# A change to a kernel

A Trainium2 kernel in raw Bass. Each change is traced through the code before it is run; then its result is given, and at the end why.

## The inputs

From the reference program:

~~~python
kernel_name = 'mk_adaln_d1_jaxref_r8_2598e1'
~~~

The reference program's inputs, by name, type and shape:

~~~text
L0_attn_x: float32 [16, 256, 256]
L0_attn_w0: float32 [2, 128, 128]
L0_attn_w1: float32 [2, 128, 128]
L0_attn_w2: float32 [2, 128, 128]
L0_attn_W_qkv: float32 [256, 768]
L0_attn_W_lr: float32 [256, 6]
L0_attn_b_lr: float32 [6]
L0_attn_W_proj: float32 [256, 256]
L0_attn_onorm_w: float32 [128]
L0_ffn_gate_w: float32 [64, 256]
L0_ffn_w_gate: float32 [64, 176, 256]
L0_ffn_w_up: float32 [64, 176, 256]
L0_ffn_w_down: float32 [64, 256, 176]
L0_ffn_sh_gate: float32 [352, 256]
L0_ffn_sh_up: float32 [352, 256]
L0_ffn_sh_down: float32 [256, 352]
L0_c: float32 [16, 256]
L0_wmod: float32 [256, 1536]
~~~

## The kernel

This version passes the check below. Parts that the changes do not touch are left out, as marked.

~~~python
from contextlib import ExitStack
import numpy as np
import concourse.bass as bass
from concourse import mybir
F32 = mybir.dt.float32
BF16 = mybir.dt.bfloat16
I32 = mybir.dt.int32
ACT = mybir.ActivationFunctionType
ALU = mybir.AluOpType
AX_X = mybir.AxisListType.X
P = 128
B, L, D = 16, 256, 256
H, HD = 2, 128
KD = D // P
N = B * L
UPB = L // P
NLR = 3 * H
CH = 64
NC = L // CH
BG = 4
NG = B // BG
E, TOPK = 64, 6
F, FS = 176, 352
# ... lines 24 to 29 stand in the diff
BIG = float(1 << 17)
class PhaseSems:
    def __init__(self, nc):
        self.nc, self.taken = nc, []
    def __enter__(self):
        return self
    def take(self, name):
        self.taken.append(self.nc.alloc_semaphore(name))
        return self.taken[-1]
    def __exit__(self, *failed):
        if not failed[0]:
            self.nc.clear_and_free_semaphores(self.taken)
            self.nc.all_engine_barrier()
class Sig:
    def __init__(self, sems, name, per, step=1, ahead=False):
        self.sem = sems.take(name)
        self.per, self.step, self.off = per, step, per if ahead else 0
    def prefill(self, eng):
        eng.sem_inc(self.sem, self.off * self.step)
    def at(self, it, j):
        return (it * self.per + (self.off + j)) * self.step
    def before(self, it, j):
        return (it * self.per + (self.off - self.per + j)) * self.step
def make_identity(nc, pool, ident, done, value=1.0):
    pool.memset(ident, 0.0).then_inc(done, 1)
    pool.wait_ge(done, 1)
    pool.affine_select(out=ident, in_=ident, compare_op=ALU.not_equal, fill=value, base=0,
                       pattern=[[-1, P]], channel_multiplier=1).then_inc(done, 1)
def phase_modulation(nc, T):
    with ExitStack() as ctx:
        sems = ctx.enter_context(PhaseSems(nc))
        def sb(name, shape, dt=F32):
            return ctx.enter_context(nc.sbuf_tensor("m_" + name, shape, dt))
        def sem(name):
            return sems.take(name)
# ... lines 65 to 97 left out
            def step(ins):
                ins.then_inc(dve_done, 1)
                n[0] += 1
                v.wait_ge(dve_done, n[0])
# ... lines 102 to 117 left out
def phase_qkv(nc, T):
    with ExitStack() as ctx:
        sems = ctx.enter_context(PhaseSems(nc))
        def sb(name, shape, dt=F32):
            return ctx.enter_context(nc.sbuf_tensor("q_" + name, shape, dt))
        def ps(name, shape, dt=F32):
            return ctx.enter_context(nc.psum_tensor("q_" + name, shape, dt))
        def sig(name, per, step=1, ahead=False):
            return Sig(sems, "q_" + name, per, step, ahead)
        ident = sb("ident", [P, P])
# ... lines 128 to 138 left out
        hT = sb("hT", [P, UPB, KD, P])
        ex = sb("ex", [P, UPB, 3 * D])
# ... lines 141 to 149 left out
        psH = ps("psH", [P, UPB, KD, P])
        psQ = ps("psQ", [P, UPB, 1024])
        psT = ps("psT", [P, 1024])
        wload = sems.take("q_wload")
        id_done = sems.take("q_ident")
        consts = sems.take("q_consts")
        carrier = sems.take("q_carrier")
# ... lines 157 to 162 left out
        h1 = sig("h1", 1)
        hd = sig("h", 1)
# ... lines 165 to 179 left out
        freed = sig("freed", 1, ahead=True)
# ... lines 181 to 183 left out
        def _(sp):
            def load(b):
                sp.dma_start(x[:, :, :], xv[bass.ds(b, 1), :, :, :].rearrange("b p u d -> (b p) u d")).then_inc(x_in.sem, 16)
                for j, dst in ((1, scale1), (0, shift)):
                    src = T["mod"][bass.ds(b, 1), j, :].broadcast_to([P, D])
                    sp.dma_start(dst[:, :], src).then_inc(x_in.sem, 16)
# ... lines 190 to 194 left out
            with sp.Fori(0, B) as it:
                sp.wait_ge(xnd.sem, xnd.at(it, 2))
                sp.sem_inc(carrier, 1)
                sp.wait_ge(hd.sem, hd.at(it, 1))
                sp.sem_inc(carrier, 1)
                load((it + 1) % B)
                for u in range(UPB):
                    row = it * L + u * P
                    sp.wait_ge(qkd.sem, qkd.at(it, u + 1))
                    sp.dma_start(T["kv"][bass.ds(row, P), :], y[:, u, D:3 * D]).then_inc(out.sem, 16)
                    sp.wait_ge(zd.sem, zd.at(it, u + 1))
                    sp.dma_start(T["zlr"][bass.ds(row, P), :], zl[:, u, :]).then_inc(out.sem, 16)
                    sp.wait_ge(tTd.sem, tTd.at(it, u + 1))
                    sp.sem_inc(carrier, 1)
# ... lines 209 to 211 left out
                sp.sem_inc(freed.sem, 1)
            sp.wait_ge(x_in.sem, x_in.at(B, 3))
        @block.gpsimd
        def _(pool):
# ... lines 216 to 220 left out
            with pool.Fori(0, B) as it:
                pool.wait_ge(ag.sem, ag.at(it, 2))
                pool.tensor_tensor(rstd[:, :], aggr[:, :, 1], eps[:, 0:UPB], ALU.add).then_inc(lv.sem, 1)
# ... lines 224 to 326 left out
def phase_rates(nc, T):
    with ExitStack() as ctx:
        sems = ctx.enter_context(PhaseSems(nc))
# ... lines 330 to 354 left out
def phase_fast_weights(nc, T):
# ... lines 356 to 358 left out
    with ExitStack() as ctx:
        sems = ctx.enter_context(PhaseSems(nc))
        def sb(name, shape, dt=F32):
            return ctx.enter_context(nc.sbuf_tensor("f_" + name, shape, dt))
        def sig(name, per, step=1, ahead=False):
            return Sig(sems, "f_" + name, per, step, ahead)
# ... lines 365 to 379 left out
        sg = sb("sg", [P, 2, D])
# ... lines 381 to 385 left out
        X = sb("X", [P, LOTS, Q, P], BF16)
# ... lines 387 to 414 left out
        firstsq, cleared = (sems.take("f_" + n) for n in ("firstsq", "cleared"))
        carrier = sems.take("f_carrier")
# ... lines 417 to 421 left out
        sgd = sig("sg", 1)
# ... lines 423 to 429 left out
        xd = sig("x", LOTS)
# ... lines 431 to 473 left out
        ofree = sig("ofree", 1, ahead=True)
# ... lines 475 to 520 left out
        def _(pe):
# ... lines 522 to 543 left out
            with pe.Fori(0, NG) as g:
                with pe.Fori(0, NC) as c:
# ... lines 546 to 589 left out
                    def poly(stage, m, a, ready, before, mine, done):
                        pe.wait_ge(ready.sem, ready.at(it, m + 1))
                        free_bank(it, m, before, mine)
                        dst = bank(stage, m)
# ... lines 594 to 765 left out
        def _(pool):
# ... lines 767 to 769 left out
            for n, (dst, value) in enumerate(((identb, 1.0), (identf, 1.0), (bc_hi, hi), (bc_lo, lo))):
                pool.memset(dst[:, :], 0.0).then_inc(cleared, 1)
                pool.wait_ge(cleared, n + 1)
                pool.affine_select(out=dst[:, :], in_=dst[:, :], compare_op=ALU.not_equal, fill=value, base=0,
                                   pattern=[[-1, P]], channel_multiplier=1).then_inc(consts, 1)
# ... lines 775 to 801 left out
def phase_project(nc, T):
    with ExitStack() as ctx:
        sems = ctx.enter_context(PhaseSems(nc))
        def sb(name, shape, dt=F32):
            return ctx.enter_context(nc.sbuf_tensor("p_" + name, shape, dt))
        def ps(name, shape, dt=F32):
            return ctx.enter_context(nc.psum_tensor("p_" + name, shape, dt))
        def sig(name, per, step=1, ahead=False):
            return Sig(sems, "p_" + name, per, step, ahead)
        KS = 3
        TAIL = FS - 2 * P
        ident = sb("ident", [P, P])
# ... lines 814 to 840 left out
        sgm = sb("sgm", [P, UPB, FS])
# ... lines 842 to 849 left out
        psD = ps("psD", [P, 512])
        wload, id_done, consts, scaled, carrier = (sems.take("p_" + n) for n in (
# ... lines 852 to 869 left out
        hd = sig("h", 1)
        htp = sig("htp", 1)
        htd = sig("ht", 1, ahead=True)
        gup = sig("gup", 2, ahead=True)
        lgd = sig("lg", 2)
        sgd = sig("sg", 2)
# ... lines 876 to 879 left out
        dp = sig("dp", 2)
        shd = sig("sh", 2, ahead=True)
        out = sig("out", 4, 16)
        freed = sig("freed", 1, ahead=True)
# ... lines 884 to 887 left out
        def _(sp):
            def load(b):
# ... lines 890 to 892 left out
                for j, dst in ((2, ga), (4, scale1), (3, shift)):
                    sp.dma_start(dst[:, :], T["mod"][bass.ds(b, 1), j, :].broadcast_to([P, D])).then_inc(in1.sem, 16)
            load(0)
            for dst, src in ((wproj, T["wproj"]), (wgate, T["gateT"]), (wsh[:, :, 0:FS], T["sgT"]), (wsh[:, :, FS:], T["suT"])):
                dst = dst if dst.shape[-1] == FS else dst[:, :, :]
                sp.dma_start(dst, src.rearrange("(k p) n -> p k n", p=P)).then_inc(wload, 16)
            sp.dma_start(wdn[:, 0:2, :], T["sdT"][0:2 * P, :].rearrange("(k p) n -> p k n", p=P)).then_inc(wload, 16)
            sp.dma_start(wdn[0:TAIL, 2, :], T["sdT"][2 * P:FS, :]).then_inc(wload, 16)
            sp.dma_start(onorm[:, :], T["onorm"].rearrange("(p a) -> p a", a=1)).then_inc(wload, 16)
            freed.prefill(sp)
            with sp.Fori(0, B) as it:
                sp.wait_ge(hd.sem, hd.at(it, 1))
                sp.sem_inc(carrier, 1)
# ... lines 906 to 909 left out
                sp.sem_inc(carrier, 1)
                sp.dma_start(rows("logits", it), lg[:, :, :]).then_inc(out.sem, 16)
                sp.wait_ge(shd.sem, shd.at(it, 2))
                sp.sem_inc(carrier, 1)
                sp.dma_start(rows("sh", it), sh[:, :, :]).then_inc(out.sem, 16)
                sp.wait_ge(out.sem, out.at(it, 4))
                sp.sem_inc(freed.sem, 1)
            sp.wait_ge(in1.sem, in1.at(B, 5))
        @block.gpsimd
        def _(pool):
# ... lines 920 to 924 left out
            with pool.Fori(0, B) as it:
                pool.wait_ge(ossd.sem, ossd.at(it, 1))
                pool.tensor_tensor(ors[:, :], oss[:, :], epsr[:, :], ALU.add).then_inc(or1.sem, 1)
# ... lines 928 to 930 left out
                pool.wait_ge(freed.sem, freed.before(it, 1))
                pool.tensor_tensor(x1[:, :, :], pg[:, :, :], x[:, :, :], ALU.add).then_inc(x1d.sem, 1)
                pool.wait_ge(ag.sem, ag.at(it, 2))
                pool.tensor_tensor(rstd[:, :], aggr[:, :, 1], eps[:, 0:UPB], ALU.add).then_inc(rs1.sem, 1)
# ... lines 935 to 940 left out
                pool.tensor_tensor(h2[:, :, :], xn[:, :, :], shift[:, :].unsqueeze(1).broadcast_to([P, UPB, D]),
                                   ALU.add).then_inc(hd.sem, 1)
        @block.tensor
        def _(pe):
# ... lines 945 to 947 left out
            pe.wait_ge(id_done, 2)
            pe.wait_ge(wload, 112)
            pe.wait_ge(scaled, 2)
            with pe.Fori(0, B) as it:
                pe.wait_ge(ond.sem, ond.at(it, 1))
                pe.wait_ge(htd.sem, htd.before(it, 1))
# ... lines 954 to 962 left out
                pe.wait_ge(hd.sem, hd.at(it, 1))
# ... lines 964 to 967 left out
                pe.wait_ge(htd.sem, htd.at(it, 1))
                for u in range(UPB):
# ... lines 970 to 976 left out
                    mm.then_inc(gup.sem, 1)
                for u in range(UPB):
# ... lines 979 to 989 left out
                    mm.then_inc(dp.sem, 1)
        @block.scalar
        def _(act):
# ... lines 993 to 996 left out
            with act.Fori(0, B) as it:
                act.wait_ge(otp.sem, otp.at(it, 1))
                act.activation(onT[:, :, :, :].rearrange("p u k t -> p (u k t)"),
                               psA[:, :, :, :].rearrange("p u k t -> p (u k t)"), ACT.Copy).then_inc(otd.sem, 1)
                act.wait_ge(htp.sem, htp.at(it, 1))
                act.wait_ge(gup.sem, gup.before(it, 2))
                act.activation(h2T[:, :, :, :].rearrange("p u k t -> p (u k t)"),
                               psA[:, :, :, :].rearrange("p u k t -> p (u k t)"), ACT.Copy).then_inc(htd.sem, 1)
                for u in range(UPB):
                    act.wait_ge(gup.sem, gup.at(it, u + 1))
                    act.activation(sgm[:, u, :], psG[:, 0:FS], ACT.Sigmoid).then_inc(sgd.sem, 1)
                for u in range(UPB):
                    act.wait_ge(hstp.sem, hstp.at(it, u + 1))
                    act.activation(hsT[:, u, 0:2, :].rearrange("p k t -> p (k t)"), psT[:, 0:2 * P], ACT.Copy)
                    act.activation(hsT[0:TAIL, u, 2, :], psT[0:TAIL, 2 * P:3 * P], ACT.Copy).then_inc(hstd.sem, 1)
                    act.wait_ge(dp.sem, dp.at(it, u + 1))
                    if u == 0:
                        act.wait_ge(freed.sem, freed.before(it, 1))
                    act.activation(sh[:, u, :], psD[:, 0:D], ACT.Copy).then_inc(shd.sem, 1)
        @block.vector
        def _(v):
# ... lines 1018 to 1022 left out
            with v.Fori(0, B) as it:
# ... lines 1024 to 1026 left out
                v.tensor_reduce(oss[:, :], osq[:, :, :].rearrange("p u (h d) -> p (u h) d", d=HD), AX_X, ALU.add).then_inc(ossd.sem, 1)
# ... lines 1028 to 1038 left out
                for u in range(UPB):
                    v.wait_ge(st.sem, st.at(it, u + 1))
                    v.sem_inc(carrier, 1)
                    v.bn_aggr(aggr[:, u, :], stats[:, u, :]).then_inc(ag.sem, 1)
                v.wait_ge(rs.sem, rs.at(it, 1))
                for u in range(UPB):
                    v.tensor_scalar(xn[:, u, :], x1[:, u, :], aggr[:, u, 0:1], rstd[:, u:u + 1],
                                    ALU.subtract, ALU.mult).then_inc(xnd.sem, 1)
                for u in range(UPB):
                    v.wait_ge(gup.sem, gup.at(it, u + 1))
                    if u == 0:
                        v.wait_ge(freed.sem, freed.before(it, 1))
                    v.tensor_copy(lg[:, u, :], psU[:, FS:FS + E]).then_inc(lgd.sem, 1)
                    v.wait_ge(sgd.sem, sgd.at(it, u + 1))
                    v.tensor_tensor(sgm[:, u, :], psG[:, 0:FS], sgm[:, u, :], ALU.mult).then_inc(h1d.sem, 1)
# ... lines 1054 to 1060 stand in the diff
        def sb(name, shape, dt=F32):
            return ctx.enter_context(nc.sbuf_tensor("t_" + name, shape, dt))
        lg = sb("lg", [P, TT, E])
        mx = sb("mx", [P, TT])
        p = sb("p", [P, TT, EP])
        rep = sb("rep", [P, TT, EP])
        top = sb("top", [P, TT, 8])
        tot = sb("tot", [P, TT])
        den = sb("den", [P, TT])
        M = sb("M", [P, TT, E])
        Mb = sb("Mb", [P, TT, E], BF16)
        Mc = sb("Mc", [P, TT, E], BF16)
        low = sb("low", [P, P], BF16)
        ones = sb("ones", [P, P], BF16)
        pos = sb("pos", [P, TT, E])
        ebase = sb("ebase", [P, E])
        wgt = sb("wgt", [P, TT, E])
        over = sb("over", [P, TT, E])
        key = sb("key", [P, TT, E])
        keys = sb("keys", [P, TT, 8])
# ... lines 1081 to 1094 stand in the diff
        def _(sp):
            sp.dma_start(lg[:, :, :], T["logits"].rearrange("(t p) e -> p t e", p=P)).then_inc(s_in, 16)
# ... lines 1097 to 1103 stand in the diff
            n = [0]
            def step(ins, name=None):
                ins.then_inc(s_v, 1)
                n[0] += 1
                if name:
                    marks[name] = n[0]
            def settle():
                v.wait_ge(s_v, n[0])
            v.memset(p[:, :, E:EP], -1.0)
            v.memset(Mc[:, 0, :], 0.0)
            step(v.memset(ones[:, :], 1.0))
            v.wait_ge(s_in, 16)
            step(v.tensor_reduce(mx[:, :], lg[:, :, :], AX_X, ALU.max))
            settle()
            step(v.tensor_tensor(lg[:, :, :], lg[:, :, :], mx[:, :].unsqueeze(2).broadcast_to([P, TT, E]), ALU.subtract), "sub")
            v.wait_ge(s_exp, 1)
            step(v.tensor_reduce(tot[:, :], p[:, :, 0:E], AX_X, ALU.add))
# ... lines 1121 to 1123 left out
            step(v.memset(top[:, :, TOPK:8], -1.0))
            step(v.tensor_reduce(den[:, :], top[:, :, 0:TOPK], AX_X, ALU.add))
            settle()
            for t in range(TT):
                step(v.match_replace(rep[:, t, :], top[:, t, :], p[:, t, :], -2.0))
            step(v.scalar_tensor_tensor(out=den[:, :], in0=tot[:, :], scalar=1e-20, in1=den[:, :], op0=ALU.mult, op1=ALU.add))
            settle()
            step(v.reciprocal(den[:, :], den[:, :]))
            step(v.tensor_scalar(M[:, :, :], rep[:, :, 0:E], -1.5, None, ALU.is_lt))
            settle()
            step(v.tensor_copy(Mb[:, :, :], M[:, :, :]))
            step(v.tensor_tensor(wgt[:, :, :], p[:, :, 0:E], M[:, :, :], ALU.mult))
            settle()
            step(v.tensor_tensor(wgt[:, :, :], wgt[:, :, :], den[:, :].unsqueeze(2).broadcast_to([P, TT, E]), ALU.mult))
            for t in range(1, TT):
                step(v.tensor_tensor(Mc[:, t, :], Mc[:, t - 1, :], Mb[:, t - 1, :], ALU.add))
                settle()
# ... lines 1141 to 1149 stand in the diff
            step(v.tensor_tensor(key[:, :, :], key[:, :, :], over[:, :, :], ALU.add))
            step(v.tensor_tensor(wgt[:, :, :], wgt[:, :, :], hit[:, :, :], ALU.mult))
            settle()
            step(v.tensor_tensor(key[:, :, :], key[:, :, :], M[:, :, :], ALU.mult))
            settle()
            for t in range(TT):
                step(v.max(keys[:, t, :], key[:, t, :]))
            settle()
            step(v.tensor_scalar(dest[:, :, :], keys[:, :, :], -1.0, None, ALU.add), "dest")
            for k in range(TOPK):
                step(v.tensor_tensor(hit[:, :, :], key[:, :, :], keys[:, :, k:k + 1].broadcast_to([P, TT, E]), ALU.is_equal))
                settle()
                step(v.tensor_tensor(hit[:, :, :], hit[:, :, :], wgt[:, :, :], ALU.mult))
                settle()
                step(v.tensor_reduce(wk[:, k, :], hit[:, :, :], AX_X, ALU.add))
# ... lines 1165 to 1170 stand in the diff
            act.preload_act_table_set("exp_and_others")
            act.wait_ge(s_v, marks["sub"])
            act.activation(p[:, :, 0:E], lg[:, :, :], ACT.Exp).then_inc(s_exp, 1)
        @block.tensor
        def _(pe):
            pe.wait_ge(s_low, 3)
            pe.wait_ge(s_v, marks["masks"])
            for c in range(4):
# ... lines 1179 to 1194 stand in the diff
            pool.memset(low[:, :], 1.0).then_inc(s_low, 1)
            pool.wait_ge(s_low, 2)
            pool.affine_select(out=low[:, :], in_=low[:, :], compare_op=ALU.is_gt, fill=0.0, base=0,
                               pattern=[[1, P]], channel_multiplier=-1).then_inc(s_low, 1)
            make_identity(nc, pool, ident[:, :], s_id)
            pool.wait_ge(s_pad, 16)
            pool.wait_ge(s_v, marks["dest"])
            for t in range(TT):
# ... lines 1203 to 1278 stand in the diff
            pool.memset(zero[:, :], 0).then_inc(cleared, 1)
# ... lines 1280 to 1382 stand in the diff
        def sb(name, shape, dt=F32):
            return ctx.enter_context(nc.sbuf_tensor("c_" + name, shape, dt))
        def sig(name, per, step=1, ahead=False):
            return Sig(sems, "c_" + name, per, step, ahead)
        idx = sb("idx", [P, UPB, 8], I32)
        zero = sb("zero", [P, 8], I32)
        g = [sb(f"g{i}", [P, TOPK, D]) for i in range(UPB)]
        x1 = sb("x1", [P, UPB, D])
        sh = sb("sh", [P, UPB, D])
        gb = sb("gb", [P, D])
        acc = sb("acc", [P, UPB, D])
        y = sb("y", [P, UPB, D])
        cleared, carrier = (sems.take("c_" + n) for n in ("cleared", "carrier"))
        l_in = sig("in", 3, 16)
        idxd = sig("idx", UPB)
        gi = [sig(f"gi{u}", TOPK, 16) for u in range(UPB)]
        accd = [sig(f"acc{u}", TOPK, ahead=True) for u in range(UPB)]
# ... lines 1400 to 1402 left out
        ofree = sig("ofree", 1, ahead=True)
# ... lines 1404 to 1407 left out
        def _(sp):
            ofree.prefill(sp)
            with sp.Fori(0, B) as it:
                sp.wait_ge(yd.sem, yd.before(it, 1))
                sp.sem_inc(carrier, 1)
                sp.dma_start(x1[:, :, :], rows("x1", it)).then_inc(l_in.sem, 16)
                sp.dma_start(sh[:, :, :], rows("sh", it)).then_inc(l_in.sem, 16)
                sp.dma_start(gb[:, :], T["mod"][bass.ds(it, 1), 5, :].broadcast_to([P, D])).then_inc(l_in.sem, 16)
                sp.wait_ge(yd.sem, yd.at(it, 1))
                sp.sem_inc(carrier, 1)
# ... lines 1418 to 1420 left out
                sp.sem_inc(ofree.sem, 1)
        @block.gpsimd
        def _(pool):
            pool.memset(zero[:, :], 0).then_inc(cleared, 1)
            for u in range(UPB):
                pool.memset(g[u][:, :, :], 0.0).then_inc(cleared, 1)
            pool.wait_ge(cleared, UPB + 1)
            with pool.Fori(0, B) as it:
                for u in range(UPB):
                    pool.wait_ge(accd[u].sem, accd[u].before(it, TOPK))
                    pool.tensor_tensor(idx[:, u, :], dest[:, bass.ds(it * UPB + u, 1), :].rearrange("p a b -> p (a b)"),
                                       zero[:, :], ALU.add).then_inc(idxd.sem, 1)
                    pool.wait_ge(idxd.sem, idxd.at(it, u + 1))
                    pool.sem_inc(carrier, 1)
# ... lines 1435 to 1441 stand in the diff
                accd[u].prefill(v)
            yd.prefill(v)
            with v.Fori(0, B) as it:
                v.wait_ge(l_in.sem, l_in.at(it, 3))
                v.wait_ge(yd.sem, yd.before(it, 1))
                for u in range(UPB):
                    v.wait_ge(gi[u].sem, gi[u].at(it, TOPK))
                for k in range(TOPK):
                    for u in range(UPB):
                        w = wk[:, k, bass.ds(it * UPB + u, 1)]
                        if k:
                            v.wait_ge(accd[u].sem, accd[u].at(it, k))
                        v.scalar_tensor_tensor(out=acc[:, u, :], in0=g[u][:, k, :], scalar=w,
                                               in1=(acc if k else sh)[:, u, :], op0=ALU.mult, op1=ALU.add).then_inc(accd[u].sem, 1)
                for u in range(UPB):
                    v.wait_ge(accd[u].sem, accd[u].at(it, TOPK))
                v.tensor_tensor(acc[:, :, :], acc[:, :, :], gb[:, :].unsqueeze(1).broadcast_to([P, UPB, D]), ALU.mult).then_inc(m1.sem, 1)
                v.wait_ge(m1.sem, m1.at(it, 1))
                v.wait_ge(ofree.sem, ofree.before(it, 1))
                v.tensor_tensor(y[:, :, :], acc[:, :, :], x1[:, :, :], ALU.add).then_inc(yd.sem, 1)
SCRATCH_KIND = "Internal"
# ... lines 1463 to 1469 stand in the diff
    phase_rates(nc, T)
    phase_fast_weights(nc, T)
    phase_project(nc, T)
# ... lines 1473 to 1481 stand in the diff
        ("wqkv", "L0_attn_W_qkv", None), ("wlr", "L0_attn_W_lr", None), ("blr", "L0_attn_b_lr", None),
        ("wproj", "L0_attn_W_proj", None), ("onorm", "L0_attn_onorm_w", None),
        ("gateT", "L0_ffn_gate_w", (1, 0)), ("wgT", "L0_ffn_w_gate", (0, 2, 1)), ("wuT", "L0_ffn_w_up", (0, 2, 1)),
        ("wdT", "L0_ffn_w_down", (0, 2, 1)), ("sgT", "L0_ffn_sh_gate", (1, 0)), ("suT", "L0_ffn_sh_up", (1, 0)),
        ("sdT", "L0_ffn_sh_down", (1, 0)), ("cT", "L0_c", (1, 0)), ("wmod", "L0_wmod", None)]
def kernel(**inputs):
    import numpy as _np
    import concourse.bacc as _bacc
    from concourse import mybir as _mybir
    from concourse.bass_utils import run_bass_kernel_spmd as _run
    nc = _bacc.Bacc("TRN2", target_bir_lowering=False, num_devices=1)
    arrays, tensors = {}, {}
    for key, name, perm in _INS:
        a = _np.asarray(inputs[name])
        a = _np.ascontiguousarray(a if perm is None else _np.transpose(a, perm))
        arrays[f"in_{key}"] = a
        tensors[key] = nc.dram_tensor(f"in_{key}", a.shape, _mybir.dt.from_np(a.dtype), kind="ExternalInput").ap()
    for key, shape in scratch_shapes().items():
        tensors[key] = nc.dram_tensor(f"scratch_{key}", shape, F32, kind=SCRATCH_KIND).ap()
    tensors["out"] = nc.dram_tensor("out_0_dram", (B, L, D), F32, kind="ExternalOutput").ap()
# ... lines 1502 to 1504 left out
~~~

## The check

Each version is built for the chip and then run in the instruction-level simulator with its race detector on. The run must end, and the outputs must be finite and agree with the reference within bounds. A version can fail by a data race, a semaphore race, a deadlock, NaN or inf, wrong values, a read of memory that it has not written, or a refusal by the build. The simulator fills memory that was never written with NaN and refuses most reads of bytes that still belong to an earlier tile.

## Change 1, to the kernel above

~~~diff
--- before.py
+++ after.py
@@ -24,6 +24,9 @@
 CAP = 2 * ((N * TOPK + E - 1) // E)
 CT = CAP // P
 TT = N // P
+NT = -(-((N * TOPK + E * (P - 1)) // P) // P) * P
+WRING = 8
+TILES_AHEAD = 8
 ACT_SET = "sigmoid_and_others"
 BASE_LR_INV = float(np.log(np.expm1(0.01)))
 NS_A, NS_B, NS_C = 3.4375, -4.78125, 2.03125
@@ -1054,7 +1057,7 @@
                     v.wait_ge(h1d.sem, h1d.at(it, u + 1))
                     v.wait_ge(hstp.sem, hstp.before(it, u + 1))
                     v.tensor_tensor(hs[:, u, :], psU[:, 0:FS], sgm[:, u, :], ALU.mult).then_inc(hsd.sem, 1)
-def phase_route(nc, T, dest, wk, slots):
+def phase_route(nc, T, dest, wk, slots, need, freed):
     EP = E + 2
     with ExitStack() as ctx:
         sems = ctx.enter_context(PhaseSems(nc))
@@ -1081,14 +1084,22 @@
         hit = sb("hit", [P, TT, E])
         wkf = sb("wkf", [P, TOPK, TT])
         tokid = sb("tokid", [P, TT])
-        pad = sb("pad", [P, E * CT])
-        tab = sb("tab", [P, 3, P])
+        cnt = sb("cnt", [P, E])
+        ntile = sb("ntile", [P, E])
+        end = sb("end", [P, 2, E])
+        tcol = sb("tcol", [P, NT // P])
+        ended = sb("ended", [P, NT // P, E])
+        texp = sb("texp", [P, NT // P])
+        pad = sb("pad", [P, NT])
+        tab = sb("tab", [P, NT // P, P])
         ident = sb("ident", [P, P])
         psC = ctx.enter_context(nc.psum_tensor("t_psC", [P, 4, 512], F32))
-        psI = ctx.enter_context(nc.psum_tensor("t_psI", [P, 3 * P], F32))
+        psI = ctx.enter_context(nc.psum_tensor("t_psI", [P, NT], F32))
+        psE = ctx.enter_context(nc.psum_tensor("t_psE", [P, 512], F32))
         s_in, s_v, s_exp, s_cnt, s_pool, s_id, s_pad, s_scat, s_tab, s_tp, s_low = (
             sems.take("t_" + n) for n in (
                 "in", "v", "exp", "cnt", "pool", "id", "pad", "scat", "tab", "tp", "low"))
+        s_need = sems.take("t_need")
         block = ctx.enter_context(nc.Block())
         marks = {}
         @block.sync
@@ -1097,7 +1108,7 @@
             sp.wait_ge(s_pool, 1)
             sp.dma_start(T["table"].rearrange("(p n) a -> p (n a)", p=P), pad[:, :]).then_inc(s_pad, 16)
             sp.wait_ge(s_scat, 16 * TT * TOPK)
-            sp.dma_start(tab[:, :, :], T["table"].rearrange("(c p n) a -> p c (n a)", c=3, p=P)).then_inc(s_tab, 16)
+            sp.dma_start(tab[:, :, :], T["table"].rearrange("(c p n) a -> p c (n a)", c=NT // P, p=P)).then_inc(s_tab, 16)
             sp.wait_ge(s_tab, 16)
         @block.vector
         def _(v):
@@ -1141,9 +1152,34 @@
             marks["masks"] = n[0]
             v.wait_ge(s_cnt, 1)
             step(v.tensor_copy(pos[:, :, :].rearrange("p t e -> p (t e)"), psC[:, :, :].rearrange("p c n -> p (c n)")))
+            step(v.tensor_copy(cnt[:, :], psE[:, 0:E]))
             settle()
+            step(v.tensor_scalar(ntile[:, :], cnt[:, :], 0.0, None, ALU.is_gt))
+            for c in range(1, CT):
+                settle()
+                step(v.scalar_tensor_tensor(out=ntile[:, :], in0=cnt[:, :], scalar=float(c * P), in1=ntile[:, :],
+                                            op0=ALU.is_gt, op1=ALU.add))
+            settle()
+            step(v.tensor_copy(end[:, 0, :], ntile[:, :]))
+            settle()
+            a, reach = 0, 1
+            while reach < E:
+                step(v.tensor_copy(end[:, 1 - a, 0:reach], end[:, a, 0:reach]))
+                step(v.tensor_tensor(end[:, 1 - a, reach:], end[:, a, reach:], end[:, a, 0:E - reach], ALU.add))
+                settle()
+                a, reach = 1 - a, 2 * reach
+            step(v.tensor_tensor(ebase[:, :], end[:, a, :], ntile[:, :], ALU.subtract))
+            step(v.memset(freed[:, 0:WRING], TILES_AHEAD))
+            step(v.tensor_scalar(freed[:, WRING:E], end[0:1, a, 0:E - WRING], float(TILES_AHEAD), None, ALU.add))
+            v.wait_ge(s_pool, 2)
+            for c in range(NT // P):
+                step(v.tensor_scalar(ended[:, c, :], end[:, a, :], tcol[:, c:c + 1], None, ALU.is_le))
+            settle()
+            step(v.tensor_scalar(ebase[:, :], ebase[:, :], float(P), 1.0, ALU.mult, ALU.add))
+            step(v.tensor_reduce(texp[:, :], ended[:, :, :], AX_X, ALU.add))
+            settle()
+            step(v.tensor_scalar(texp[:, :], texp[:, :], float(E - 1), 1.0, ALU.min, ALU.add), "texp")
             step(v.tensor_scalar(over[:, :, :], pos[:, :, :], float(CAP), BIG, ALU.is_ge, ALU.mult))
-            v.wait_ge(s_pool, 2)
             step(v.tensor_tensor(key[:, :, :], pos[:, :, :], ebase[:, :].unsqueeze(1).broadcast_to([P, TT, E]), ALU.add))
             step(v.tensor_scalar(hit[:, :, :], pos[:, :, :], float(CAP), None, ALU.is_lt))
             settle()
@@ -1165,6 +1201,8 @@
                 settle()
             v.wait_ge(s_tp, 1)
             step(v.tensor_copy(slots[:, :], psI[:, :]))
+            v.wait_ge(s_need, 1)
+            step(v.tensor_copy(need[:, :], psE[0:1, P:P + NT]))
             settle()
         @block.scalar
         def _(act):
@@ -1179,16 +1217,21 @@
                 tiles = slice(8 * c, 8 * c + 8)
                 pe.matmul(psC[:, c, :], low[:, :], Mb[:, tiles, :].rearrange("p t e -> p (t e)"), start=True, stop=False)
                 mm = pe.matmul(psC[:, c, :], ones[:, :], Mc[:, tiles, :].rearrange("p t e -> p (t e)"), start=False, stop=True)
-            mm.then_inc(s_cnt, 1)
+            pe.matmul(psE[:, 0:E], ones[:, :], Mb[:, TT - 1, :], start=True, stop=False)
+            pe.matmul(psE[:, 0:E], ones[:, :], Mc[:, TT - 1, :], start=False, stop=True).then_inc(s_cnt, 1)
+            pe.wait_ge(s_id, 2)
+            pe.wait_ge(s_v, marks["texp"])
+            for c in range(NT // P):
+                mm = pe.matmul(psE[0:1, (c + 1) * P:(c + 2) * P], texp[:, c:c + 1], ident[:, :], start=True, stop=True)
+            mm.then_inc(s_need, 1)
             pe.wait_ge(s_tab, 16)
-            pe.wait_ge(s_id, 2)
-            for c in range(3):
+            for c in range(NT // P):
                 mm = pe.transpose(psI[:, c * P:(c + 1) * P], tab[:, c, :], ident[:, :])
             mm.then_inc(s_tp, 1)
         @block.gpsimd
         def _(pool):
             pool.memset(pad[:, :], float(2 * N)).then_inc(s_pool, 1)
-            pool.iota(ebase[:, :], pattern=[[CAP, E]], base=1, channel_multiplier=0,
+            pool.iota(tcol[:, :], pattern=[[P, NT // P]], base=0, channel_multiplier=1,
                       allow_small_or_imprecise_dtypes=True).then_inc(s_pool, 1)
             pool.iota(tokid[:, :], pattern=[[P, TT]], base=0, channel_multiplier=1,
                       allow_small_or_imprecise_dtypes=True).then_inc(s_low, 1)
@@ -1203,76 +1246,72 @@
                 for k in range(TOPK):
                     pool.indirect_dma_start(out=T["table"], out_offset=bass.IndirectOffsetOnAxis(dest[:, t, k:k + 1], 0),
                                             in_=tokid[:, t:t + 1], in_offset=None,
-                                            bounds_check=E * CAP - 1, oob_is_err=False).then_inc(s_scat, 16)
-def phase_experts(nc, T, slots):
-    NE = 2
-    TI = NE * CT
+                                            bounds_check=NT * P - 1, oob_is_err=False).then_inc(s_scat, 16)
+def phase_experts(nc, T, slots, need, freed):
+    NB = WRING
+    TI = 8
     TAIL = F - P
-    GB = 4
+    GB = 8
+    OB = 4
+    NI = NT // TI
     with ExitStack() as ctx:
         sems = ctx.enter_context(PhaseSems(nc))
         def sb(name, shape, dt=F32):
             return ctx.enter_context(nc.sbuf_tensor("e_" + name, shape, dt))
         def ps(name, shape, dt=F32):
             return ctx.enter_context(nc.psum_tensor("e_" + name, shape, dt))
-        def sig(name, per, step=1, ahead=False):
-            return Sig(sems, "e_" + name, per, step, ahead)
         ident = sb("ident", [P, P])
-        wgu = sb("wgu", [P, NE, KD, 2 * F])
-        wd = sb("wd", [P, NE, 2, D])
+        wgu = sb("wgu", [P, NB, KD, 2 * F])
+        wd = sb("wd", [P, NB, 2, D])
         xg = [sb(f"xg{i}", [P, D]) for i in range(GB)]
         idx = sb("idx", [P, TI], I32)
-        zero = sb("zero", [P, CT], I32)
+        zero = sb("zero", [P, TI // 2], I32)
         xT = sb("xT", [P, 2, KD, P])
         sgm = sb("sgm", [P, 2, F])
         hh = sb("hh", [P, 2, F])
         hT = sb("hT", [P, 2, 2, P])
-        eo = sb("eo", [P, 4, D])
+        eo = sb("eo", [P, OB, D])
         psX = ps("psX", [P, 2, 512])
         psGU = ps("psGU", [P, 2, 512])
         psH = ps("psH", [P, 2, 512])
         psD = ps("psD", [P, 2, 512])
-        id_done, cleared, carrier = (sems.take("e_" + n) for n in ("ident", "cleared", "carrier"))
-        w_in = [sig(f"w_in{i}", 4, 16) for i in range(NE)]
-        gi = [sig(f"gi{i}", TI // GB, 16) for i in range(GB)]
-        idxd = sig("idx", NE)
-        xp = sig("xp", TI, ahead=True)
-        xd = sig("x", TI, ahead=True)
-        gup = sig("gup", TI, ahead=True)
-        sgd = sig("sg", TI)
-        h1 = sig("h1", TI)
-        hd = sig("h", TI, ahead=True)
-        hp = sig("hp", TI, ahead=True)
-        htd = sig("ht", TI, ahead=True)
-        dp = sig("dp", TI, ahead=True)
-        eod = sig("eo", TI, ahead=True)
-        out = [sig(f"out{i}", TI // 4, 16) for i in range(4)]
-        ofree = sig("ofree", TI, ahead=True)
+        id_done, cleared, carrier, a_carrier, w_in, ready = (sems.take("e_" + n) for n in (
+            "ident", "cleared", "carrier", "a_carrier", "w_in", "ready"))
+        gi = [sems.take(f"e_gi{i}") for i in range(GB)]
+        out = [sems.take(f"e_out{i}") for i in range(OB)]
+        idxd = sems.take("e_idx")
+        xp, xd, gup, sgd, h1, hd, hp, htd, dp, eod = (sems.take("e_" + n) for n in (
+            "xp", "x", "gup", "sg", "h1", "h", "hp", "ht", "dp", "eo"))
         block = ctx.enter_context(nc.Block())
         eov = T["eo"].rearrange("(r p) n -> r p n", p=P)
+        def thru(n):
+            return TILES_AHEAD + 1 + n
+        def steps(eng, step, after):
+            for n in range(TI):
+                step(n, n % TI)
+            with eng.Fori(1, NI) as it:
+                for j in range(TI):
+                    step(it * TI + j, j)
+            for n in range(NT, NT + after):
+                step(n, n % TI)
+        def real(n, lag):
+            return not isinstance(n, int) or 0 <= n - lag < NT
         @block.sync
         def _(sp):
-            ofree.prefill(sp)
-            with sp.Fori(0, E // NE) as it:
-                for e in range(NE):
-                    sp.wait_ge(dp.sem, dp.before(it, (e + 1) * CT))
-                    sp.sem_inc(carrier, 1)
-                    ex = it * NE + e
-                    for c, key in enumerate(("wgT", "wuT")):
-                        sp.dma_start(wgu[:, e, :, c * F:(c + 1) * F], T[key].rearrange("e (k p) n -> e p k n", p=P)
-                                     [bass.ds(ex, 1), :, :, :].rearrange("e p k n -> (e p) k n")).then_inc(w_in[e].sem, 16)
-                    sp.dma_start(wd[:, e, 0, :], T["wdT"][bass.ds(ex, 1), 0:P, :].rearrange("e p n -> (e p) n")).then_inc(w_in[e].sem, 16)
-                    sp.dma_start(wd[0:TAIL, e, 1, :], T["wdT"][bass.ds(ex, 1), P:F, :].rearrange("e p n -> (e p) n")).then_inc(w_in[e].sem, 16)
-                for j in range(TI):
-                    sp.wait_ge(eod.sem, eod.at(it, j + 1))
-                    sp.sem_inc(carrier, 1)
-                    sp.dma_start(eov[bass.ds(it * TI + j, 1), :, :].rearrange("r p n -> (r p) n"), eo[:, j % 4, :]).then_inc(out[j % 4].sem, 16)
-                    if j >= 2:
-                        sp.wait_ge(out[(j - 2) % 4].sem, out[(j - 2) % 4].at(it, (j - 2) // 4 + 1))
-                        sp.sem_inc(ofree.sem, 1)
-                for j in (TI - 2, TI - 1):
-                    sp.wait_ge(out[j % 4].sem, out[j % 4].at(it, j // 4 + 1))
-                    sp.sem_inc(ofree.sem, 1)
+            with sp.Fori(0, E) as ex:
+                sp.wait_ge(dp, sp.value_load(freed[0:1, bass.ds(ex, 1)], min_val=1, max_val=TILES_AHEAD + NT))
+                sp.sem_inc(carrier, 1)
+                buf = ex % NB
+                for c, key in enumerate(("wgT", "wuT")):
+                    sp.dma_start(wgu[:, bass.ds(buf, 1), :, c * F:(c + 1) * F].rearrange("p b k n -> p (b k) n"),
+                                 T[key].rearrange("e (k p) n -> e p k n", p=P)
+                                 [bass.ds(ex, 1), :, :, :].rearrange("e p k n -> (e p) k n")).then_inc(w_in, 16)
+                sp.dma_start(wd[:, bass.ds(buf, 1), 0, :].rearrange("p b n -> p (b n)"),
+                             T["wdT"][bass.ds(ex, 1), 0:P, :].rearrange("e p n -> (e p) n")).then_inc(w_in, 16)
+                sp.dma_start(wd[0:TAIL, bass.ds(buf, 1), 1, :].rearrange("p b n -> p (b n)"),
+                             T["wdT"][bass.ds(ex, 1), P:F, :].rearrange("e p n -> (e p) n")).then_inc(w_in, 16)
+                sp.wait_ge(w_in, (ex + 1) * 64)
+                sp.sem_inc(ready, 1)
         @block.gpsimd
         def _(pool):
             make_identity(nc, pool, ident[:, :], id_done)
@@ -1280,103 +1319,119 @@
             for i in range(GB):
                 pool.memset(xg[i][:, :], 0.0).then_inc(cleared, 1)
             pool.wait_ge(cleared, GB + 1)
-            with pool.Fori(0, E // NE) as it:
+            with pool.Fori(0, NI) as it:
                 for j in range(TI):
-                    if j % CT == 0:
-                        pool.wait_ge(xp.sem, xp.before(it, j + CT))
-                        pool.tensor_tensor(idx[:, j:j + CT], slots[:, bass.ds(it * TI + j, CT)], zero[:, :], ALU.add).then_inc(idxd.sem, 1)
-                        pool.wait_ge(idxd.sem, idxd.at(it, j // CT + 1))
-                    pool.wait_ge(xp.sem, xp.before(it, j + 1 + TI - GB) if j < GB else xp.at(it, j + 1 - GB))
+                    n = it * TI + j
+                    if j % 4 == 0:
+                        pool.wait_ge(xp, thru(n - 5))
+                        pool.tensor_tensor(idx[:, j:j + 4], slots[:, bass.ds(n, 4)], zero[:, :], ALU.add).then_inc(idxd, 1)
+                        pool.wait_ge(idxd, it * 2 + (j // 4 + 1))
+                    pool.wait_ge(xp, thru(n - GB))
                     pool.sem_inc(carrier, 1)
                     pool.indirect_dma_start(out=xg[j % GB][:, :], out_offset=None, in_=T["h2"],
                                             in_offset=bass.IndirectOffsetOnAxis(idx[:, j:j + 1], 0),
-                                            bounds_check=N - 1, oob_is_err=False).then_inc(gi[j % GB].sem, 16)
+                                            bounds_check=N - 1, oob_is_err=False).then_inc(gi[j % GB], 16)
         @block.tensor
         def _(pe):
             for s in (xp, gup, hp, dp):
-                s.prefill(pe)
+                pe.sem_inc(s, TILES_AHEAD)
             pe.wait_ge(id_done, 2)
-            with pe.Fori(0, E // NE) as it:
-                def prev(sg, j, lag):
-                    pe.wait_ge(sg.sem, sg.before(it, j + 1 + TI - lag) if j < lag else sg.at(it, j + 1 - lag))
-                def turn_x(j):
-                    pe.wait_ge(gi[j % GB].sem, gi[j % GB].at(it, j // GB + 1))
-                    prev(xd, j, 2)
-                    for k in range(KD):
-                        mm = pe.transpose(psX[:, j % 2, k * P:(k + 1) * P], xg[j % GB][:, k * P:(k + 1) * P], ident[:, :])
-                    mm.then_inc(xp.sem, 1)
-                def gate_up(j):
-                    e = j // CT
-                    if j % CT == 0:
-                        pe.wait_ge(w_in[e].sem, w_in[e].at(it, 4))
-                    pe.wait_ge(xd.sem, xd.at(it, j + 1))
-                    prev(hd, j, 2)
-                    for k in range(KD):
-                        mm = pe.matmul(psGU[:, j % 2, 0:2 * F], xT[:, j % 2, k, :], wgu[:, e, k, :], start=(k == 0), stop=(k == KD - 1))
-                    mm.then_inc(gup.sem, 1)
-                def turn_h(j):
-                    pe.wait_ge(hd.sem, hd.at(it, j + 1))
-                    prev(htd, j, 2)
-                    pe.transpose(psH[:, j % 2, 0:P], hh[:, j % 2, 0:P], ident[:, :])
-                    pe.transpose(psH[0:TAIL, j % 2, P:2 * P], hh[:, j % 2, P:F], ident[:, :]).then_inc(hp.sem, 1)
-                def down(j):
-                    e = j // CT
-                    pe.wait_ge(htd.sem, htd.at(it, j + 1))
-                    prev(eod, j, 2)
-                    pe.matmul(psD[:, j % 2, 0:D], hT[:, j % 2, 0, :], wd[:, e, 0, :], start=True, stop=False)
-                    pe.matmul(psD[:, j % 2, 0:D], hT[0:TAIL, j % 2, 1, :], wd[0:TAIL, e, 1, :], start=False, stop=True).then_inc(dp.sem, 1)
-                turn_x(0)
-                for j in range(TI + 2):
-                    if j + 1 < TI:
-                        turn_x(j + 1)
-                    if 1 <= j < TI + 1:
-                        turn_h(j - 1)
-                    if j < TI:
-                        gate_up(j)
-                    if j >= 1 and j - 1 < TI:
-                        down(j - 1)
+            bufs = {}
+            def turn_x(n, j):
+                pe.wait_ge(gi[j % GB], (n - j) // TI * 16 + 16 if isinstance(n, int) else (n - j + TI) * (16 // TI))
+                pe.wait_ge(xd, thru(n - 2))
+                for k in range(KD):
+                    mm = pe.transpose(psX[:, j % 2, k * P:(k + 1) * P], xg[j % GB][:, k * P:(k + 1) * P], ident[:, :])
+                mm.then_inc(xp, 1)
+            def expert_of(n):
+                return pe.value_load(need[0:1, n:n + 1] if isinstance(n, int) else need[0:1, bass.ds(n, 1)],
+                                     min_val=1, max_val=E)
+            def gate_up(n, j):
+                e1 = expert_of(n)
+                pe.wait_ge(ready, e1)
+                pe.wait_ge(xd, thru(n))
+                pe.wait_ge(hd, thru(n - 2))
+                for k in range(KD):
+                    mm = pe.matmul(psGU[:, j % 2, 0:2 * F], xT[:, j % 2, k, :],
+                                   wgu[:, bass.ds((e1 + (NB - 1)) % NB, 1), k, :].rearrange("p b n -> p (b n)"),
+                                   start=(k == 0), stop=(k == KD - 1))
+                mm.then_inc(gup, 1)
+            def turn_h(n, j):
+                pe.wait_ge(hd, thru(n))
+                pe.wait_ge(htd, thru(n - 2))
+                pe.transpose(psH[:, j % 2, 0:P], hh[:, j % 2, 0:P], ident[:, :])
+                pe.transpose(psH[0:TAIL, j % 2, P:2 * P], hh[:, j % 2, P:F], ident[:, :]).then_inc(hp, 1)
+            def down(n, j):
+                e1 = expert_of(n)
+                pe.wait_ge(htd, thru(n))
+                pe.wait_ge(eod, thru(n - 2))
+                buf = bass.ds((e1 + (NB - 1)) % NB, 1)
+                pe.matmul(psD[:, j % 2, 0:D], hT[:, j % 2, 0, :], wd[:, buf, 0, :].rearrange("p b n -> p (b n)"),
+                          start=True, stop=False)
+                pe.matmul(psD[:, j % 2, 0:D], hT[0:TAIL, j % 2, 1, :], wd[0:TAIL, buf, 1, :].rearrange("p b n -> p (b n)"),
+                          start=False, stop=True).then_inc(dp, 1)
+            def step(n, j):
+                if real(n, 0):
+                    turn_x(n, j)
+                if real(n, 1):
+                    gate_up(n - 1, (j - 1) % TI)
+                if real(n, 2):
+                    turn_h(n - 2, (j - 2) % TI)
+                if real(n, 3):
+                    down(n - 3, (j - 3) % TI)
+            steps(pe, step, 3)
         @block.scalar
         def _(act):
-            xd.prefill(act)
-            eod.prefill(act)
+            for s in (xd, eod):
+                act.sem_inc(s, TILES_AHEAD)
+            for s in out:
+                act.sem_inc(s, 16)
             act.preload_act_table_set(ACT_SET)
-            with act.Fori(0, E // NE) as it:
-                def prev(sg, j, lag):
-                    act.wait_ge(sg.sem, sg.before(it, j + 1 + TI - lag) if j < lag else sg.at(it, j + 1 - lag))
-                for j in range(TI + 2):
-                    if j < TI:
-                        act.wait_ge(xp.sem, xp.at(it, j + 1))
-                        prev(gup, j, 2)
-                        act.activation(xT[:, j % 2, :, :].rearrange("p k t -> p (k t)"), psX[:, j % 2, 0:KD * P], ACT.Copy).then_inc(xd.sem, 1)
-                    if 1 <= j < TI + 1:
-                        act.wait_ge(gup.sem, gup.at(it, j))
-                        act.activation(sgm[:, (j - 1) % 2, :], psGU[:, (j - 1) % 2, 0:F], ACT.Sigmoid).then_inc(sgd.sem, 1)
-                    if j >= 2:
-                        i = j - 2
-                        act.wait_ge(dp.sem, dp.at(it, i + 1))
-                        prev(ofree, i, 4)
-                        act.activation(eo[:, i % 4, :], psD[:, i % 2, 0:D], ACT.Copy).then_inc(eod.sem, 1)
+            def round_of(n, j):
+                return n // OB * 16 if isinstance(n, int) else (n - j % OB) * (16 // OB)
+            def step(n, j):
+                if real(n, 0):
+                    act.wait_ge(xp, thru(n))
+                    act.wait_ge(gup, thru(n - 2))
+                    act.activation(xT[:, j % 2, :, :].rearrange("p k t -> p (k t)"), psX[:, j % 2, 0:KD * P],
+                                   ACT.Copy).then_inc(xd, 1)
+                if real(n, 1):
+                    b = (j - 1) % 2
+                    act.wait_ge(gup, thru(n - 1))
+                    act.activation(sgm[:, b, :], psGU[:, b, 0:F], ACT.Sigmoid).then_inc(sgd, 1)
+                if real(n, 3):
+                    m, b = n - 3, (j - 3) % TI
+                    act.wait_ge(dp, thru(m))
+                    act.wait_ge(out[b % OB], round_of(m, b) + 16)
+                    act.activation(eo[:, b % OB, :], psD[:, b % 2, 0:D], ACT.Copy).then_inc(eod, 1)
+                if real(n, 4):
+                    m, b = n - 4, (j - 4) % TI
+                    act.wait_ge(eod, thru(m))
+                    act.sem_inc(a_carrier, 1)
+                    dst = eov[m, :, :] if isinstance(m, int) else eov[bass.ds(m, 1), :, :].rearrange("r p n -> (r p) n")
+                    act.dma_start(dst, eo[:, b % OB, :]).then_inc(out[b % OB], 16)
+            steps(act, step, 4)
+            for b in range(OB):
+                act.wait_ge(out[b], 16 * (NT // OB + 1))
         @block.vector
         def _(v):
-            hd.prefill(v)
-            htd.prefill(v)
-            with v.Fori(0, E // NE) as it:
-                def prev(sg, j, lag):
-                    v.wait_ge(sg.sem, sg.before(it, j + 1 + TI - lag) if j < lag else sg.at(it, j + 1 - lag))
-                for j in range(TI + 1):
-                    if j < TI:
-                        b = j % 2
-                        v.wait_ge(sgd.sem, sgd.at(it, j + 1))
-                        v.tensor_tensor(sgm[:, b, :], psGU[:, b, 0:F], sgm[:, b, :], ALU.mult).then_inc(h1.sem, 1)
-                        v.wait_ge(h1.sem, h1.at(it, j + 1))
-                        prev(hp, j, 2)
-                        v.tensor_tensor(hh[:, b, :], psGU[:, b, F:2 * F], sgm[:, b, :], ALU.mult).then_inc(hd.sem, 1)
-                    if j >= 1:
-                        i, b = j - 1, (j - 1) % 2
-                        v.wait_ge(hp.sem, hp.at(it, i + 1))
-                        prev(dp, i, 2)
-                        v.tensor_copy(hT[:, b, 0, :], psH[:, b, 0:P])
-                        v.tensor_copy(hT[0:TAIL, b, 1, :], psH[0:TAIL, b, P:2 * P]).then_inc(htd.sem, 1)
+            for s in (sgd, h1, hd, htd):
+                v.sem_inc(s, TILES_AHEAD)
+            def step(n, j):
+                if real(n, 1):
+                    m, b = n - 1, (j - 1) % 2
+                    v.wait_ge(hp, thru(m))
+                    v.wait_ge(dp, thru(m - 2))
+                    v.tensor_copy(hT[:, b, 0, :], psH[:, b, 0:P])
+                    v.tensor_copy(hT[0:TAIL, b, 1, :], psH[0:TAIL, b, P:2 * P]).then_inc(htd, 1)
+                if real(n, 0):
+                    b = j % 2
+                    v.wait_ge(sgd, thru(n))
+                    v.tensor_tensor(sgm[:, b, :], psGU[:, b, 0:F], sgm[:, b, :], ALU.mult).then_inc(h1, 1)
+                    v.wait_ge(h1, thru(n))
+                    v.wait_ge(hp, thru(n - 2))
+                    v.tensor_tensor(hh[:, b, :], psGU[:, b, F:2 * F], sgm[:, b, :], ALU.mult).then_inc(hd, 1)
+            steps(v, step, 1)
 def phase_combine(nc, T, dest, wk):
     with ExitStack() as ctx:
         sems = ctx.enter_context(PhaseSems(nc))
@@ -1435,7 +1490,7 @@
                     for k in range(TOPK):
                         pool.indirect_dma_start(out=g[u][:, k, :], out_offset=None, in_=T["eo"],
                                                 in_offset=bass.IndirectOffsetOnAxis(idx[:, u, k:k + 1], 0),
-                                                bounds_check=E * CAP - 1, oob_is_err=False).then_inc(gi[u].sem, 16)
+                                                bounds_check=NT * P - 1, oob_is_err=False).then_inc(gi[u].sem, 16)
         @block.vector
         def _(v):
             for u in range(UPB):
@@ -1463,7 +1518,7 @@
 def scratch_shapes():
     return {"mod": (B, 6, D), "kv": (N, 2 * D), "lr": (N, NLR), "zlr": (N, NLR), "qkvT": (3 * H, HD, N),
             "o": (N, D), "x1": (N, D), "h2": (N, D), "sh": (N, D), "logits": (N, E),
-            "table": (E * CAP, 1), "eo": (E * CAP, D)}
+            "table": (NT * P, 1), "eo": (NT * P, D)}
 def program(nc, T):
     phase_modulation(nc, T)
     phase_qkv(nc, T)
@@ -1473,9 +1528,11 @@
     with ExitStack() as ctx:
         dest = ctx.enter_context(nc.sbuf_tensor("dest", [P, TT, 8], I32))
         wk = ctx.enter_context(nc.sbuf_tensor("wk", [P, TOPK, TT], F32))
-        slots = ctx.enter_context(nc.sbuf_tensor("slots", [P, E * CT], I32))
-        phase_route(nc, T, dest, wk, slots)
-        phase_experts(nc, T, slots)
+        slots = ctx.enter_context(nc.sbuf_tensor("slots", [P, NT], I32))
+        need = ctx.enter_context(nc.sbuf_tensor("need", [1, NT], I32))
+        freed = ctx.enter_context(nc.sbuf_tensor("freed", [1, E], I32))
+        phase_route(nc, T, dest, wk, slots, need, freed)
+        phase_experts(nc, T, slots, need, freed)
         phase_combine(nc, T, dest, wk)
 _INS = [("x", "L0_attn_x", None), ("w0", "L0_attn_w0", None), ("w1", "L0_attn_w1", None), ("w2", "L0_attn_w2", None),
         ("w0T", "L0_attn_w0", (0, 2, 1)), ("w1T", "L0_attn_w1", (0, 2, 1)), ("w2T", "L0_attn_w2", (0, 2, 1)),
~~~

### Trace

1. The hunks in order.
- Constants: adds `NT`, `WRING = 8`, `TILES_AHEAD = 8`.
- Route signature: adds `need` and `freed`.
- Route buffers: `cnt`, `ntile`, `end`, `tcol`, `ended`, `texp`; `pad` and `tab` resized; `psI` is [P, NT]; new `psE`, `s_need`.
- Route sync: the table read has `c=NT // P`.
- Route vector: tile counts, prefix sum, `ebase`, `freed`, `texp`, then the copy to `need`.
- Route tensor: count matmuls and `texp` matmuls in `psE`. Route gpsimd: iota into `tcol`, new bounds.
- Experts: an 8-slot weight ring, semaphores counted from 8, stores moved to the scalar queue.
- Combine and program: new bounds, shapes and two shared tiles.

2. Constants. N = 4096, TOPK = 6, so 24576 assignments; CAP = 768, CT = 6, TT = 32. (24576 + 64·127)//128 = 255, rounded up to 256, so NT = 256, NT // P = 2, NI = 32. The sum of ceil(cnt/128) is at most 255, so every start tile fits.

3. PSUM in route. psC takes 4 banks, psI 1 KiB, psE 2 KiB. Even if the allocator packs without padding, psE columns 0:64, 128:256 and 256:384 each stay inside one bank. Could the vector engine read a bank while PE writes it? It reads psC and psE after `s_cnt`, set by PE's last count matmul. PE then holds at `pe.wait_ge(s_v, marks["texp"])`, a mark later than both copies. The reads of psI and psE come after `s_tp`, PE's last increment. No overlap remains.

4. Count. `ones.T @ Mb[31] + ones.T @ Mc[31]`, with Mc[31] the sum of Mb[0..30], gives the full count on every partition. The accumulation group is start then stop with no other start in between. PE's wait on `marks["masks"]` stands after the Mc loop.

5. Tile numbers. `ntile` starts as cnt > 0 and gains cnt > 128c for c = 1..5, which is min(ceil(cnt/128), 6). Each in-place update follows a `settle()`. The prefix runs reach = 1, 2, 4, 8, 16, 32, six flips, ending at a = 0. Each pass reads one half and writes disjoint parts of the other, then settles. `ebase = end - ntile` is written by the vector engine now, replacing the pool's iota, and is settled before being scaled to 128·start + 1. A second settle precedes `key`.

6. Who writes `tcol` before `ended` reads it? The pool's second increment of `s_pool`; `v.wait_ge(s_pool, 2)` was moved above that loop. tcol[p,c] = 128c + p. The number of experts with end <= tile is the owner, empty experts included. min 63 then +1 gives 1..64. The trailing tiles get 64, and `ready` does reach 64.

7. Shape of `texp[:, c:c+1]` against `ident`: [128,1] and [128,128] give [1,128] at psE columns 128 and 256. `need` copies P:P+NT = 128:384, both blocks. `s_id` is now waited on before ident is used. Can PE hang here? texp needs only counts and iotas. The scatter needs `dest`, which does not need `s_need`. The table read needs the scatter. The vector engine waits on `s_tp` and `s_need` last. No cycle; a closing `settle()` covers `slots` and `need`.

8. Table. 32768 rows, viewed as 128 × 256, match `pad`. The read as c=2, p=128, n=128 puts row c·16384 + 128p + n in tab[p,c,n]. The transpose gives slots[n, 128c + p], tile 128c + p, row n. Padding 8192 exceeds N − 1, so the gather skips those rows. xg was cleared, so skipped rows stay finite. An assignment with pos >= 768 gets BIG and is out of bounds, as 131072 > 32767; its weight is zeroed by `hit`.

9. Pool in experts. At n = 0 it waits xp >= thru(-5) = 4 and thru(-8) = 1; PE's prefill of 8 meets both. At n = 8 the gather waits for 9, tile 0 transposed. Rewriting idx[:, 0:4] at n = 8 waits thru(3) = 12, so gathers 0..3 have landed. idxd values are 2it + 1 and 2it + 2, which match. gi: 16 for n < 8, then (8it + 8)·2 = 16(it + 1); one gather is in flight per semaphore.

10. Is `sgd`, prefilled by vector but raised by scalar, a semaphore race? The scalar's first increment follows gup >= 9, so PE's gate_up(0), which waited hd >= 7. The vector engine adds to `sgd` before `hd`. The two increments are therefore ordered.

11. Pipeline order. PE at step n does turn_x(n), gate_up(n−1), turn_h(n−2), down(n−3). gate_up(n−1) needs xd(n−1), which needs xp(n−1) and gup(n−3) from earlier steps, and hd(n−3). turn_h(n−2) needs hd(n−2): sgd(n−2) from gup(n−2) in step n−1, after hT(n−3) from hp(n−3), also step n−1. down(n−3) needs htd(n−3) from that same hp, and eod(n−5) from dp(n−5), step n−2. Everything is from earlier steps. Tails: PE runs to n = 258, scalar to 259, vector to 256; `real` keeps each stage to tiles 0..255.

12. Two-deep buffers. psX is held by xd(n−2), psGU by hd(n−2), psH by htd(n−2), psD by eod(n−2). Scalar rewrites sgm after gup(m), which followed hd(m−2). hh waits on hp(m−2), hT on dp(m−2), xT on gup(n−2). Each names the last reader.

13. Weight ring. freed is 8 for ex < 8, else end[ex−8] + 8. dp reaches 8 + k once k tiles are down, so slot ex % 8 is released exactly when expert ex−8's tiles finish. gate_up reads lie earlier on PE, whose matmuls complete in program order, as the Trainium skill's TensorE page states. PE uses (e1 + 7) % 8, the same slot. w_in waits for 64(ex + 1), the full total, so `ready` means landed.

14. Can the ring lock up? At gate_up(m) PE has issued down through m−3. Expert e needs tiles through end[e−8] − 1. A lock needs seven successive experts holding under two tiles together; the average load is 384 tokens, three tiles each. Remote.

15. Stores. out[i] starts at 16. The copy of tile m waits for 16·(m//4) + 16: m = 0 gives 16, m = 4 gives 32, and the dynamic m = 5 gives (5 − 1)·4 + 16 = 32. The final wait is 16·65 = 1040 = 16 + 64·16. The Trainium skill's DMA page says a DMA semaphore must be 0 at first DMA use; here `act.sem_inc(s, 16)` precedes. Arithmetic and ordering hold, since only one store per semaphore is in flight and the prefill is earlier on the same engine. That rule remains a doubt, since the printed lines do not show whether a tool checks it.

16. Operands. Dynamic slices of one slot collapse a size-1 dim; moving width is 352 <= 512. Ring memory is 22528 + 16384 bytes per partition, modest. `need` and `freed` are written a phase earlier, with the barrier in `PhaseSems.__exit__`.

17. Weighing. No certain fault was found. The riskiest new access is the load into wgu at `ex % NB`, closed by `sp.wait_ge(dp, sp.value_load(freed...))`. Residual doubts are the prefilled store semaphores and register-valued waits and operands in the build. The forecast is a pass.

Verdict before the run: it passes the check (chance of passing: 77 in 100).

### Result

The version passed the check.

## Why change 1 passed

A near version deadlocked:

~~~text
DeadlockException: Deadlock detected!
simulate(): machine quiescent with 5 timeline(s) still parked — deadlock:
  The program has branches, so an instruction said to be still to come may never run.
  Core 0: PE is stuck at I-4158 (EventSemaphore, just before kernel.py:1344): e_gi0 (Sem106) is 512 and must be >= 528. Everything found on this core that adds to it has run; PL I-3061 (DMACopy, kernel.py:1331) is the last in program order.
[cut]
~~~

From that version to this one (the hunks that bear on the fault; one other is left out):

~~~diff
--- before.py
+++ after.py
@@ -1287,6 +1287,6 @@
         def thru(n):
             return TILES_AHEAD + 1 + n
-        def steps(eng, step, before, after):
-            for n in range(-before, TI):
+        def steps(eng, step, after):
+            for n in range(TI):
                 step(n, n % TI)
             with eng.Fori(1, NI) as it:
@@ -1372,13 +1372,13 @@
                           start=False, stop=True).then_inc(dp, 1)
             def step(n, j):
-                if real(n, -1):
-                    turn_x(n + 1, (j + 1) % TI)
                 if real(n, 0):
-                    gate_up(n, j)
+                    turn_x(n, j)
                 if real(n, 1):
-                    turn_h(n - 1, (j - 1) % TI)
+                    gate_up(n - 1, (j - 1) % TI)
                 if real(n, 2):
-                    down(n - 2, (j - 2) % TI)
-            steps(pe, step, 1, 2)
+                    turn_h(n - 2, (j - 2) % TI)
+                if real(n, 3):
+                    down(n - 3, (j - 3) % TI)
+            steps(pe, step, 3)
         @block.scalar
         def _(act):
@@ -1391,25 +1391,25 @@
                 return n // OB * 16 if isinstance(n, int) else (n - j % OB) * (16 // OB)
             def step(n, j):
-                if real(n, -1):
-                    m = n + 1
-                    act.wait_ge(xp, thru(m))
-                    act.wait_ge(gup, thru(m - 2))
-                    act.activation(xT[:, (j + 1) % 2, :, :].rearrange("p k t -> p (k t)"), psX[:, (j + 1) % 2, 0:KD * P],
+                if real(n, 0):
+                    act.wait_ge(xp, thru(n))
+                    act.wait_ge(gup, thru(n - 2))
+                    act.activation(xT[:, j % 2, :, :].rearrange("p k t -> p (k t)"), psX[:, j % 2, 0:KD * P],
                                    ACT.Copy).then_inc(xd, 1)
-                if real(n, 0):
-                    act.wait_ge(gup, thru(n))
-                    act.activation(sgm[:, j % 2, :], psGU[:, j % 2, 0:F], ACT.Sigmoid).then_inc(sgd, 1)
-                if real(n, 2):
-                    m, b = n - 2, (j - 2) % TI
+                if real(n, 1):
+                    b = (j - 1) % 2
+                    act.wait_ge(gup, thru(n - 1))
+                    act.activation(sgm[:, b, :], psGU[:, b, 0:F], ACT.Sigmoid).then_inc(sgd, 1)
+                if real(n, 3):
+                    m, b = n - 3, (j - 3) % TI
                     act.wait_ge(dp, thru(m))
                     act.wait_ge(out[b % OB], round_of(m, b) + 16)
                     act.activation(eo[:, b % OB, :], psD[:, b % 2, 0:D], ACT.Copy).then_inc(eod, 1)
-                if real(n, 3):
-                    m, b = n - 3, (j - 3) % TI
+                if real(n, 4):
+                    m, b = n - 4, (j - 4) % TI
                     act.wait_ge(eod, thru(m))
                     act.sem_inc(a_carrier, 1)
                     dst = eov[m, :, :] if isinstance(m, int) else eov[bass.ds(m, 1), :, :].rearrange("r p n -> (r p) n")
                     act.dma_start(dst, eo[:, b % OB, :]).then_inc(out[b % OB], 16)
-            steps(act, step, 1, 3)
+            steps(act, step, 4)
             for b in range(OB):
                 act.wait_ge(out[b], 16 * (NT // OB + 1))
~~~

The easiest place to break is the end of the register loop. The code's own rule is that `real` returns True for any `n` that is not an int, so inside `eng.Fori(1, NI)` it filters nothing. Only lags of zero or more keep tile numbers legal there. PE now runs `turn_x(n, j)` under `real(n, 0)`. In the loop n runs from 8 to 255, so with lags 0 to 4 the tiles lie between 4 and 255. The later tiles drain in `for n in range(NT, NT + after)`, where n is an int and `real` does cut.

At n = 255 the wait is (255 − 7 + 8)·2 = 512 on `gi[7]`, exactly the pool's 32 gathers of 16.

The near version ran `turn_x(n + 1, (j + 1) % TI)` under `real(n, -1)`. Its last trip asked for tile 256 on `gi[0]`: (256 − 0 + 8)·2 = 528. The pool had added 32·16 = 512, with I-3061 the last in program order, so PE parked at I-4158. The scalar code had the same look-ahead, `m = n + 1` with `act.wait_ge(xp, thru(m))`. The message shows only the PE wait.

The trace in hindsight. Step 11 came nearest: its dependency walk and tail bounds 258, 259 and 256 recount correctly. Its words "`real` keeps each stage to tiles 0..255" are false inside the loop, where `real` is always True; n from 8 to 255 with lags 0 to 4 does it, and `real` acts only on the int trips. The trace therefore never weighed the one-tile look-ahead.

Step 9's formula, 16(it + 1), gives 512 at it = 31, as needed.

Step 14 rests on the average load; the run shows no lock for these inputs only. The pass settles the build doubt of step 17. The prefilled `out` semaphores of step 15 pass the checker, but the DMA page's "must be 0 at first DMA use" stays open for a chip (not run).

To carry over. When a software pipeline is split into int trips and a register loop, evaluate every stage's tile index and wait at the loop's last trip, because a Python guard on `isinstance(n, int)` cannot drop a look-ahead there.
